# A change to a kernel

A Trainium2 kernel in raw Bass. Each change is traced through the code before it is run; then its result is given, and at the end why.

## The inputs

From the reference program:

~~~python
kernel_name = 'mk_cond_resid_d2_seqx_r2_8f828c'
~~~

The reference program's inputs, by name, type and shape:

~~~text
x: float32 [128, 128, 512]
cond_1024: float32 [128, 512]
mask_Bx1x1xS_ff0: float32 [128, 1, 1, 128]
L0_cond_c_attn_w: float32 [512, 1536]
L0_cond_c_attn_b: float32 [1536]
L0_cond_c_proj_w: float32 [512, 512]
L0_cond_c_proj_b: float32 [512]
L0_cond_uk_w: float32 [512, 512]
L0_cond_uk_b: float32 [512]
L0_cond_uv_w: float32 [512, 512]
L0_cond_uv_b: float32 [512]
L1_cond_weight: float32 [1, 512, 512, 1]
~~~

## The kernel

This version passes the check below. Parts that the changes do not touch are left out, as marked.

~~~python
from contextlib import ExitStack
import concourse.bass as bass
from concourse import mybir
ALU = mybir.AluOpType
ACT = mybir.ActivationFunctionType
F32 = mybir.dt.float32
F32R = mybir.dt.float32r
P = 128
NB = 128
PAIRS = NB // 2
E = 512
NC = E // P
HD = 32
HC = P // HD
H = E // HD
KEYS = P + 1
IMG = P
KPAD = KEYS + 1
MASK_OUT = -10000.0
LOWEST = -3.4e38
QSCALE = float(HD) ** -0.5
WSCALE = float(E) ** -0.5
EPS = 1e-8
class Pair:
    def __init__(self, k):
        self.k = k
    def at(self, d):
        return Pair(self.k + d)
    @property
    def slot(self):
        return self.k % 2
    def count(self, per, n):
        return self.k * per + n
    def dma(self, n=1):
        return (self.k // 2 + n) * 16
    def batch(self):
        return 2 * self.k
def build(nc, x, xt, condT_in, ysc_in, mask, wqkv, bqkv, wproj, bproj, ukT_in, uvT_in, uv_b, biases_in, l1T_in, out):
    x_v = x.rearrange("b s e -> s b e")
    out_v = out.rearrange("b s e -> s b e")
    vrow_dram = nc.dram_tensor("v_rows", [NB, E], F32, kind="Internal").ap()
    pblocks = [nc.dram_tensor(f"p_blocks{b}", [P, HC, H * HD], F32, kind="Internal").ap() for b in range(2)]
    with ExitStack() as ctx:
        def sb(name, shape, dt=F32):
            return ctx.enter_context(nc.sbuf_tensor(name, shape, dt))
        def sem(name):
            return ctx.enter_context(nc.semaphore(name))
# ... lines 48 to 60 left out
        dnorm = sb("dnorm", [P, NB, NC])
# ... lines 62 to 64 left out
        xb = sb("xb", [P, 2, 2, E])
# ... lines 66 to 71 left out
        S = [sb(f"S{b}", [P, H, KEYS]) for b in range(2)]
# ... lines 73 to 77 left out
        yx_hi = sb("yx_hi", [P, NC, 2, P], F32R)
        yx_lo = sb("yx_lo", [P, NC, 2, P], F32R)
# ... lines 80 to 90 left out
        att = ctx.enter_context(nc.psum_tensor("att", [P, 4, 512], F32))
        A = ctx.enter_context(nc.psum_tensor("A", [P, 2, 512], F32))
        B = ctx.enter_context(nc.psum_tensor("B", [P, 2, 512], F32))
        qbias, kbias, ukbias, uvbias = (biases[:, n, :] for n in range(4))
        def chunks_of(t):
            return t.rearrange("p (c n) -> p c n", c=NC)
# ... lines 97 to 114 left out
        ident_ready, mask_zero, k_zero = sem("ident_ready"), sem("mask_zero"), sem("k_zero")
# ... lines 116 to 124 left out
        stored = [sem(f"stored{n}") for n in range(2)]
# ... lines 126 to 129 left out
        khi_done, qhi_done, v_kept = sem("khi_done"), sem("qhi_done"), sem("v_kept")
        s_done, s_kept = sem("s_done"), sem("s_kept")
        causal_step, causal_ready = sem("causal_step"), sem("causal_ready")
        floor_done = sem("floor_done")
# ... lines 134 to 140 left out
        p_placed = [sem(f"p_placed{b}") for b in range(2)]
        turned = sem("turned")
        turned_act, turned_dve = sem("turned_act"), sem("turned_dve")
        av_done = sem("av_done")
        ahi_done, alo_done = sem("ahi_done"), sem("alo_done")
        proj_done = sem("proj_done")
        xb_done = sem("xb_done")
        x1_done = sem("x1_done")
        yx_done = sem("yx_done")
        yhi_done, ylo_done = sem("yhi_done"), sem("ylo_done")
        l1_done = sem("l1_done")
        out_done = sem("out_done")
        late = att[:, 2:4]
        y_hi, y_lo = k_hi[:, :, :, 0:P], k_lo[:, :, :, 0:P]
        def turned_bank(b, c):
            return att[:, 2 + c % 2, :]
        def turned_heads(b, c):
            return turned_bank(b, c).rearrange("p (h i q) -> p i h q", h=HC, i=HC), pT[b][:, :, HC * c:HC * c + HC, :]
        block = ctx.enter_context(nc.Block())
        def columns(unit, c):
            return unit[:, c // 2, 256 * (c % 2):256 * (c % 2) + 256]
        def run_pairs(step):
            for k in range(PAIRS):
                step(Pair(k), k > 0, k < PAIRS - 1)
        LAST = Pair(PAIRS - 1)
        ROUNDS = (range(0, 3), range(3, 6), range(6, 8))
        KIMG, VROW, VIMG, DN = range(4)
        BANKS = att[:, 0, :], A[:, 0, :], A[:, 1, :], att[:, 2, :]
        def chunked(u):
            return BANKS[u].rearrange("p (c n) -> p c n", c=NC)
        @block.sync
        def _(sp):
            def load_x(p):
                sp.dma_start(xin[:], x_v[:, bass.ds(p.batch(), 2), :]).then_inc(x_loaded, 16)
            def load_xt(p):
                sp.dma_start(xT[:].rearrange("p c b t -> p (c b t)"), xt[p.k]).then_inc(xt_loaded, 16)
            def load_mask(p):
                rows = mask[bass.ds(p.batch(), 2), 0, 0, :].partition_broadcast(P)
                sp.dma_start(maskb[:, p.slot, :, 0:P], rows).then_inc(mask_loaded[p.slot], 16)
            def load_vrow(p):
                rows = vrow_dram[bass.ds(p.batch(), 2), :].partition_broadcast(P)
                sp.dma_start(vrow[:], rows).then_inc(vrow_loaded, 16)
            w_v = wqkv.rearrange("(c p) n -> p c n", p=P)
            def load_w(m):
                for half in range(2):
                    n = slice(2 * half, 2 * half + 2)
                    sp.dma_start(w_stage[m][:, n, :], w_v[:, n, w_columns[m]]).then_inc(w_loaded[2 * m + half], 16)
# ... lines 188 to 209 left out
            def place_p(p, b):
                sp.wait_ge(blocks_done, p.count(2, b + 1))
                if p.k:
                    sp.wait_ge(p_placed[b], p.count(64, 0))
                sp.dma_start(pblocks[b], pB[b][:].rearrange("p j h q -> p j (h q)")).then_inc(p_sent[b], 16)
            def take_p(p, b):
                sp.wait_ge(p_sent[b], p.count(16, 16))
                if p.k:
                    sp.wait_ge(av_done, p.at(-1).count(2, b + 1))
                if p.k == 0:
                    sp.wait_ge(unit_done, DN + 1)
                for j in range(HC):
                    sp.dma_start(pT[b][HD * j:HD * j + HD].rearrange("a i h q -> a i (h q)"),
                                 pblocks[b][:, j, :].rearrange("(i a) f -> a i f", i=HC)).then_inc(p_placed[b], 16)
            def store(q):
                sp.wait_ge(out_done, q.count(2, 2))
                sp.dma_start(out_v[:, bass.ds(q.batch(), 2), :], xb[:, q.slot]).then_inc(stored[q.slot], 16)
            def step(p, back, ahead):
                if p.k > 1:
                    store(p.at(-2))
                if not ahead:
                    return
                if ahead:
                    if back:
                        sp.wait_ge(max_done, p.at(-1).count(2, 2))
                    load_mask(p.at(1))
                    sp.wait_ge(v_kept, p.count(2, 2))
                    load_vrow(p.at(1))
                if p.k + 2 < PAIRS:
                    sp.wait_ge(xlo_done, p.at(1).count(1, 1))
                    load_xt(p.at(2))
                place_p(p, 0)
                take_p(p, 0)
                place_p(p, 1)
                if ahead:
                    sp.wait_ge(xb_done, p.count(1, 1))
                    load_x(p.at(1))
                take_p(p, 1)
            run_pairs(step)
            store(LAST.at(-1))
            for a in range(2):
                cols = slice(2 * P * a, 2 * P * a + 2 * P)
                sp.wait_ge(out_done, LAST.count(2, a + 1))
                sp.dma_start(out_v[:, bass.ds(LAST.batch(), 2), cols],
                             xb[:, LAST.slot, :, cols]).then_inc(stored[LAST.slot], 16)
            for n in range(2):
                sp.wait_ge(stored[n], 16 * (PAIRS // 2 + (n == LAST.slot)))
        @block.gpsimd
        def _(pool):
            nc.gpsimd.memset(ident0[:], 0.0).then_inc(ident_ready, 1)
            pool.wait_ge(ident_ready, 1)
            nc.gpsimd.affine_select(out=ident[:], in_=ident0[:], compare_op=ALU.not_equal, fill=1.0, base=0,
                                    pattern=[[-1, P]], channel_multiplier=1).then_inc(ident_ready, 1)
            nc.gpsimd.memset(maskb[:, :, :, IMG:KEYS], 0.0).then_inc(mask_zero, 1)
            for t in (k_hi, k_lo):
                nc.gpsimd.memset(t[:, :, :, KEYS:KPAD].bitcast(F32), 0.0).then_inc(k_zero, 1)
            nc.gpsimd.memset(causal_scale[:], QSCALE).then_inc(causal_step, 1)
            nc.gpsimd.memset(causal_floor[:], 0.0).then_inc(causal_step, 1)
            pool.wait_ge(causal_step, 2)
# ... lines 269 to 272 left out
            def floor_mask(p):
                pool.wait_ge(mask_loaded[p.slot], p.dma())
                rows = maskb[:, p.slot, :, 0:P]
                nc.gpsimd.tensor_tensor(rows, rows, causal_floor[:].unsqueeze(1).to_broadcast([P, 2, P]),
                                        ALU.add).then_inc(floor_done, 1)
            def scale_y(q, b):
                pool.wait_ge(x1_done, q.count(2, b + 1))
                nc.gpsimd.tensor_tensor(
                    yx[:, :, b, :], xb[:, q.slot, b].rearrange("p (c l) -> p c l", c=NC),
                    ysc[:, q.batch() + b, :].unsqueeze(2).to_broadcast([P, NC, P]),
                    ALU.mult).then_inc(yx_done, 1)
            def keep_xT_lo(p):
                pool.wait_ge(xhi_done, p.count(1, 1))
                nc.gpsimd.tensor_tensor(xT_lo[:, p.slot], xT[:], xT_hi[:, p.slot].bitcast(F32),
                                        ALU.subtract).then_inc(xlo_done, 1)
            def normalize(p, b, chunks):
                pool.wait_ge(rz_done, p.count(2, b + 1))
                for c in chunks:
                    heads = slice(HC * c, HC * c + HC)
                    s = S[b][:, heads, 0:P]
                    nc.gpsimd.tensor_tensor(s, s, rz[:, b, heads].unsqueeze(2).to_broadcast([P, HC, P]),
                                            ALU.mult).then_inc(norm_done, 1)
            def add_bias(p):
                pool.wait_ge(x_loaded, p.count(16, 16))
                if p.k == 0:
                    pool.wait_ge(rows_loaded, 16 * 3)
                    pool.wait_ge(w_lo_done, 6)
                if p.k > 1:
                    pool.wait_ge(stored[p.slot], p.at(-2).dma())
                nc.gpsimd.tensor_tensor(xb[:, p.slot], xin[:],
                                        pbias[:].unsqueeze(1).to_broadcast([P, 2, E]), ALU.add).then_inc(xb_done, 1)
            keep_xT_lo(Pair(0))
            floor_mask(Pair(0))
            def square_weights():
                pool.wait_ge(ysc_loaded, 16)
                y_chunks = ysc[:].rearrange("p b c -> p c b")
                nc.gpsimd.tensor_tensor(ysq, y_chunks, y_chunks, ALU.mult).then_inc(wsq_done, 1)
                pool.wait_ge(l_loaded, 16)
                pool.wait_ge(unit_done, KIMG + 1)
                for c in range(NC):
                    nc.gpsimd.tensor_tensor(w_sq[:, c], l_stage[:, c], l_stage[:, c], ALU.mult).then_inc(wsq_done, 1)
            def refine_demod_root():
                pool.wait_ge(dn_step, 2)
                nc.gpsimd.tensor_tensor(dn_r, dn_t, dn_t, ALU.mult).then_inc(dn_newton, 1)
                pool.wait_ge(dn_newton, 1)
                nc.gpsimd.tensor_tensor(dn_r, dn_r, dn_u, ALU.mult).then_inc(dn_newton, 1)
                pool.wait_ge(dn_newton, 2)
                nc.gpsimd.tensor_scalar(dn_r, dn_r, -0.5 * WSCALE, 1.5 * WSCALE, ALU.mult, ALU.add)\
                    .then_inc(dn_newton, 1)
                pool.wait_ge(dn_newton, 3)
                nc.gpsimd.tensor_tensor(dnorm[:].rearrange("p b d -> p d b"), dn_t, dn_r,
                                        ALU.mult).then_inc(dn_newton, 1)
            square_weights()
            def step(p, back, ahead):
                if ahead:
                    keep_xT_lo(p.at(1))
                if p.k == 1:
                    refine_demod_root()
                normalize(p, 0, range(NC))
                if back:
                    scale_y(p.at(-1), 0)
                if ahead:
                    normalize(p, 1, range(0, 1))
                if back:
                    scale_y(p.at(-1), 1)
                normalize(p, 1, range(1 if ahead else 0, NC))
                if ahead:
                    floor_mask(p.at(1))
                add_bias(p)
            run_pairs(step)
            scale_y(LAST, 0)
            scale_y(LAST, 1)
        @block.scalar
        def _(act):
            def keep_xT_hi(p):
                act.wait_ge(xt_loaded, p.count(16, 16))
                if p.k > 1:
                    act.wait_ge(v_done, p.at(-2).count(2, 2))
                nc.scalar.activation(xT_hi[:, p.slot], xT[:], ACT.Copy).then_inc(xhi_done, 1)
            def keep_q_hi(p, half):
                act.wait_ge(q_done, p.count(2, half + 1))
                for c in range(2 * half, 2 * half + 2):
                    last = nc.scalar.activation(qc_hi[:, c, :], columns(B, c), ACT.Identity, bias=qbias[:, c:c + 1])
                last.then_inc(qhi_done, 1)
            def keep_k_hi(p):
                act.wait_ge(k_done, p.count(1, 1))
                for c in range(NC):
                    nc.scalar.activation(k_hi[:, c, :, 0:P],
                                         columns(A, c).rearrange("p (b t) -> p b t", b=2), ACT.Identity,
                                         bias=kbias[:, c:c + 1])
                nc.scalar.activation(k_hi[:, :, :, IMG].rearrange("p c b -> p b c"),
                                     kimgT[:, bass.ds(p.batch(), 2), :], ACT.Copy).then_inc(khi_done, 1)
            def exps(p, b, heads):
                if heads[0] == 0:
                    act.wait_ge(max_done, p.count(2, b + 1))
                for h in heads:
                    last = nc.scalar.activation(S[b][:, h, :], S[b][:, h, :], ACT.Exp, bias=nmax[:, b, h:h + 1],
                                                accum_out=zsum[:, b, h:h + 1])
                if h == H - 1:
                    last.then_inc(exp_done, 1)
            def keep_yx_hi(q, b, hi=yx_hi):
                act.wait_ge(yx_done, q.count(2, b + 1))
                nc.scalar.activation(hi[:, :, b], yx[:, :, b], ACT.Copy).then_inc(yhi_done, 1)
            def keep_image(u, dst, bias):
                act.wait_ge(unit_done, u + 1)
                for c in range(NC):
                    last = nc.scalar.activation(dst[:, :, c], chunked(u)[:, c, :], ACT.Identity,
                                                bias=bias[:, c:c + 1])
                last.then_inc(unit_kept, 1)
            def keep_w_hi(m):
                for half in range(2):
                    n = slice(2 * half, 2 * half + 2)
                    act.wait_ge(w_loaded[2 * m + half], 16)
                    nc.scalar.activation(w_hi[:, n, w_columns[m]], w_stage[m][:, n, :], ACT.Copy)\
                        .then_inc(w_hi_done, 1)
            def keep_wp_hi(half):
                n = slice(2 * half, 2 * half + 2)
                act.wait_ge(wp_loaded, 16)
                nc.scalar.activation(wp_hi[:, n, :], wp_stage[:, n, :], ACT.Copy).then_inc(wp_hi_done, 1)
            def keep_l_hi(half):
                n = slice(2 * half, 2 * half + 2)
                act.wait_ge(l_loaded, 16)
                nc.scalar.activation(l_hi[:, n], l_stage[:, n], ACT.Copy).then_inc(l_hi_done, 1)
# ... lines 396 to 401 left out
            act.wait_ge(unit_kept, 1)
            keep_k_hi(Pair(0))
            keep_wp_hi(0)
            keep_q_hi(Pair(0), 0)
            keep_wp_hi(1)
            keep_q_hi(Pair(0), 1)
            def step(p, back, ahead):
                if ahead:
                    keep_xT_hi(p.at(1))
                if not back:
                    keep_l_hi(0)
                    keep_l_hi(1)
                cuts = (12, H) if ahead else (6, 12)
                exps(p, 0, range(0, cuts[0]))
                if back:
                    keep_aT_hi(p.at(-1), 0)
                exps(p, 0, range(cuts[0], cuts[1]))
                if back:
                    keep_aT_hi(p.at(-1), 1)
                if not ahead:
                    exps(p, 0, range(cuts[1], H))
                if not back:
                    keep_image(VIMG, vimgT, uvbias)
                exps(p, 1, range(H))
                if not back:
                    act.wait_ge(dn_step, 1)
                    nc.scalar.activation(dn_r, dn_u, ACT.Sqrt).then_inc(dn_root, 1)
                if back:
                    keep_yx_hi(p.at(-1), 0)
                if ahead:
                    keep_k_hi(p.at(1))
                if back:
                    keep_yx_hi(p.at(-1), 1)
                if ahead:
                    keep_q_hi(p.at(1), 0)
                    keep_q_hi(p.at(1), 1)
            def keep_aT_hi(p, b):
                act.wait_ge(av_done, p.count(2, b + 1))
                for c in range(NC):
                    last = nc.scalar.activation(aT_hi[:, b, c, :], att[:, b, P * c:P * c + P], ACT.Identity,
                                                bias=vimgT[:, p.batch() + b, c:c + 1])
                last.then_inc(ahi_done, 1)
            def keep_turned(b, c):
                act.wait_ge(turned, NC * b + c + 1)
                src, dst = turned_heads(b, c)
                nc.scalar.activation(dst, src, ACT.Copy).then_inc(turned_act, 1)
            run_pairs(step)
            keep_turned(1, 0)
            keep_aT_hi(LAST, 0)
            keep_turned(1, 2)
            keep_aT_hi(LAST, 1)
            keep_yx_hi(LAST, 0, y_hi)
            keep_yx_hi(LAST, 1, y_hi)
        @block.vector
        def _(dve):
            def splits_low(out_ap, in_ap, hi_ap):
                return nc.vector.tensor_tensor(out_ap, in_ap, hi_ap.bitcast(F32), ALU.subtract)
            def keep_k_lo(p):
                dve.wait_ge(khi_done, p.count(1, 1))
                for c in range(NC):
                    nc.vector.scalar_tensor_tensor(
                        out=k_lo[:, c, :, 0:P], in0=columns(A, c).rearrange("p (b t) -> p b t", b=2),
                        scalar=kbias[:, c:c + 1], in1=k_hi[:, c, :, 0:P].bitcast(F32), op0=ALU.add, op1=ALU.subtract)
                nc.vector.tensor_tensor(
                    k_lo[:, :, :, IMG].rearrange("p c b -> p b c"),
                    kimgT[:, bass.ds(p.batch(), 2), :], k_hi[:, :, :, IMG].bitcast(F32).rearrange("p c b -> p b c"),
                    ALU.subtract).then_inc(klo_done, 1)
            def keep_q_lo(p, half):
                dve.wait_ge(qhi_done, p.count(2, half + 1))
                for c in range(2 * half, 2 * half + 2):
                    last = nc.vector.scalar_tensor_tensor(
                        out=qc_lo[:, c, :], in0=columns(B, c), scalar=qbias[:, c:c + 1],
                        in1=qc_hi[:, c, :].bitcast(F32), op0=ALU.add, op1=ALU.subtract)
                last.then_inc(qlo_done, 1)
            def keep_v(p, b):
                dve.wait_ge(vrow_loaded, p.count(16, 16))
                dve.wait_ge(v_done, p.count(2, b + 1))
                nc.vector.tensor_tensor(v[:, p.slot, b, :], B[:, b, :], vrow[:, b, :], ALU.add).then_inc(v_kept, 1)
            def keep_scores(p, r):
                units = ROUNDS[r]
                dve.wait_ge(s_done, p.count(3, r + 1))
                if p.k == 0:
                    dve.wait_ge(causal_ready, 2)
                for b in range(2):
                    kept = [n for n in units if n // NC == b]
# ... lines 487 to 491 left out
                    nc.vector.tensor_tensor(
                        S[b][:, heads, :].rearrange("p (c j) k -> p j c k", j=HC), scores[:, :, :, 0:KEYS],
                        causal_scale[:].unsqueeze(1).unsqueeze(1).to_broadcast([P, HC, len(kept), KEYS]),
                        ALU.mult).then_inc(s_kept, len(kept))
            def row_max(p, b, h0, h1):
                dve.wait_ge(floor_done, p.count(1, 1))
                dve.wait_ge(s_kept, p.count(8, NC * b + (h1 + HC - 1) // HC))
                for h in range(h0, h1):
                    last = nc.vector.tensor_tensor_reduce(
                        out=S[b][:, h, :], in0=S[b][:, h, :], in1=maskb[:, p.slot, b, :], scale=1.0, scalar=LOWEST,
                        op0=ALU.add, op1=ALU.max, accum_out=pmax[:, b, h:h + 1])
                if h1 < H:
                    return
                last.then_inc(rowmax_done, 1)
                dve.wait_ge(rowmax_done, p.count(2, b + 1))
                nc.vector.tensor_scalar(nmax[:, b, :], pmax[:, b, :], -1.0, None, ALU.mult).then_inc(max_done, 1)
            def invert_sum(p, b):
                dve.wait_ge(exp_done, p.count(2, b + 1))
                nc.vector.reciprocal(rz[:, b, :], zsum[:, b, :]).then_inc(rz_done, 1)
            def transpose_blocks(p, b):
                dve.wait_ge(norm_done, p.count(8, 4 * b + 4))
                if p.k:
                    dve.wait_ge(p_sent[b], p.count(16, 0))
                nc.vector.transpose(pB[b][:].rearrange("p j h q -> p h j q"), S[b][:, :, 0:P]).then_inc(blocks_done, 1)
            def first_residual(q, b):
                if b == 0:
                    dve.wait_ge(xb_done, q.count(1, 1))
                dve.wait_ge(proj_done, q.count(2, b + 1))
                nc.vector.tensor_tensor(xb[:, q.slot, b], B[:, b, :], xb[:, q.slot, b], ALU.add).then_inc(x1_done, 1)
            def keep_yx_lo(q, b, hi=yx_hi, lo=yx_lo):
                dve.wait_ge(yhi_done, q.count(2, b + 1))
                splits_low(lo[:, :, b], yx[:, :, b], hi[:, :, b]).then_inc(ylo_done, 1)
            def keep_turned(b, c):
                dve.wait_ge(turned, NC * b + c + 1)
                src, dst = turned_heads(b, c)
                nc.vector.tensor_copy(dst, src).then_inc(turned_dve, 1)
            def demodulate(q, unit):
                for a in range(2):
                    dve.wait_ge(l1_done, q.count(2, a + 1))
                    for d in range(2 * a, 2 * a + 2):
                        for b in range(2):
                            x1 = xb[:, q.slot, b, P * d:P * d + P]
                            last = nc.vector.scalar_tensor_tensor(
                                out=x1, in0=columns(unit, d)[:, P * b:P * b + P],
                                scalar=dnorm[:, q.batch() + b, d:d + 1], in1=x1, op0=ALU.mult, op1=ALU.add)
                    last.then_inc(out_done, 1)
            def keep_aT_lo(p, b):
                dve.wait_ge(ahi_done, p.count(2, b + 1))
                for c in range(NC):
                    last = nc.vector.scalar_tensor_tensor(
                        out=aT_lo[:, b, c, :], in0=att[:, b, P * c:P * c + P],
                        scalar=vimgT[:, p.batch() + b, c:c + 1], in1=aT_hi[:, b, c, :].bitcast(F32),
                        op0=ALU.add, op1=ALU.subtract)
                last.then_inc(alo_done, 1)
            def keep_w_lo(m):
                for half in range(2):
                    n = slice(2 * half, 2 * half + 2)
                    dve.wait_ge(w_hi_done, 2 * m + half + 1)
                    splits_low(w_lo[:, n, w_columns[m]], w_stage[m][:, n, :],
                               w_hi[:, n, w_columns[m]]).then_inc(w_lo_done, 1)
            def keep_wp_lo(half):
                n = slice(2 * half, 2 * half + 2)
                dve.wait_ge(wp_hi_done, half + 1)
                splits_low(wp_lo[:, n, :], wp_stage[:, n, :], wp_hi[:, n, :]).then_inc(wp_lo_done, 1)
            def keep_l_lo(half):
                n = slice(2 * half, 2 * half + 2)
                dve.wait_ge(l_hi_done, half + 1)
                splits_low(l_lo[:, n], l_stage[:, n], l_hi[:, n]).then_inc(l_lo_done, 1)
            def make_vrow():
                dve.wait_ge(unit_done, VROW + 1)
                dve.wait_ge(vrow_ready, 1)
                nc.vector.tensor_tensor(vrow_st, vb_bc, BANKS[VROW], ALU.subtract).then_inc(vrow_ready, 1)
            keep_w_lo(0)
            keep_w_lo(1)
# ... lines 566 to 570 left out
            keep_q_lo(Pair(0), 1)
            dve.wait_ge(rows_loaded, 16 * 3)
            nc.vector.tensor_tensor(vb_bc, vb_bc, uvb_bc, ALU.subtract).then_inc(vrow_ready, 1)
            def take_demod_sum():
                dve.wait_ge(unit_done, DN + 1)
                nc.vector.tensor_scalar(dn_u, chunked(DN), WSCALE * WSCALE, EPS, ALU.mult, ALU.add)\
                    .then_inc(dn_step, 1)
            def invert_demod_root():
                dve.wait_ge(dn_root, 1)
                nc.vector.reciprocal(dn_t, dn_r).then_inc(dn_step, 1)
            def first_step(p):
                keep_scores(p, 0)
# ... lines 583 to 592 left out
                keep_v(p, 1)
                dve.wait_ge(wsq_done, 1 + NC)
                transpose_blocks(p, 0)
                take_demod_sum()
# ... lines 597 to 602 left out
            def step(p, back, ahead):
                if not back:
                    return first_step(p)
                keep_scores(p, 0)
                row_max(p, 0, 0, 6)
                keep_scores(p, 1)
                row_max(p, 0, 6, H)
                keep_scores(p, 2)
                row_max(p, 1, 0, H)
                if not ahead:
                    return last_step(p)
                keep_v(p, 0)
                if back:
                    keep_aT_lo(p.at(-1), 0)
                invert_sum(p, 0)
                if back:
                    keep_v(p, 1)
                    keep_aT_lo(p.at(-1), 1)
                    first_residual(p.at(-1), 0)
                transpose_blocks(p, 0)
                if back:
                    first_residual(p.at(-1), 1)
                invert_sum(p, 1)
                if back:
                    keep_yx_lo(p.at(-1), 0)
                if ahead:
                    keep_k_lo(p.at(1))
                if back:
                    keep_yx_lo(p.at(-1), 1)
                if ahead:
                    keep_q_lo(p.at(1), 0)
                    keep_q_lo(p.at(1), 1)
                transpose_blocks(p, 1)
                if p.k == 1:
                    dve.wait_ge(dn_newton, 4)
                demodulate(p.at(-1), A)
            def last_step(p):
                keep_v(p, 0)
                keep_aT_lo(p.at(-1), 0)
                keep_v(p, 1)
                invert_sum(p, 0)
                keep_aT_lo(p.at(-1), 1)
                first_residual(p.at(-1), 0)
                first_residual(p.at(-1), 1)
                keep_turned(0, 0)
                keep_turned(0, 1)
                invert_sum(p, 1)
                keep_turned(0, 2)
                keep_turned(0, 3)
                keep_turned(1, 1)
                keep_aT_lo(p, 0)
                keep_turned(1, 3)
                keep_yx_lo(p.at(-1), 0)
                keep_yx_lo(p.at(-1), 1)
                keep_aT_lo(p, 1)
                first_residual(p, 0)
                first_residual(p, 1)
                keep_yx_lo(p, 0, y_hi, y_lo)
                keep_yx_lo(p, 1, y_hi, y_lo)
                demodulate(p.at(-1), A)
                demodulate(p, late)
            run_pairs(step)
        @block.tensor
        def _(pe):
            def transpose(out_ap, in_ap):
                return nc.tensor.transpose(out_ap, in_ap, ident[:])
            def three_products(out_ap, lhs_rhs_pairs):
                n = len(lhs_rhs_pairs)
                for i, ((l_h, l_l), (r_h, r_l)) in enumerate(lhs_rhs_pairs):
                    nc.tensor.matmul(out_ap, l_h, r_h, start=(i == 0), stop=False)
                    nc.tensor.matmul(out_ap, l_h, r_l, start=False, stop=False)
                    last = nc.tensor.matmul(out_ap, l_l, r_h, start=False, stop=(i == n - 1))
                return last
            def x_moving(p, n):
                return tuple(t[:, p.slot, n].rearrange("p b t -> p (b t)") for t in (xT_hi, xT_lo))
            def project_k(p, half):
                pe.wait_ge(xlo_done, p.count(1, 1))
                if p.k > 0:
                    pe.wait_ge(klo_done, p.at(-1).count(1, 1))
                if p.k > 2:
                    pe.wait_ge(out_done, p.at(-3).count(2, 2))
                for c in range(2 * half, 2 * half + 2):
                    w = slice(E + P * c, E + P * c + P)
                    last = three_products(columns(A, c), [((w_hi[:, n, w], w_lo[:, n, w]), x_moving(p, n))
                                                          for n in range(NC)])
                if half:
                    last.then_inc(k_done, 1)
            def project_q(p, back):
                for c in range(NC):
                    if p.k > 1 and c % 2 == 0:
                        pe.wait_ge(x1_done, p.at(-2).count(2, c // 2 + 1))
                    w = slice(P * c, P * c + P)
                    last = three_products(columns(B, c), [((w_hi[:, n, w], w_lo[:, n, w]), x_moving(p, n))
                                                          for n in range(NC)])
                    if c % 2:
                        last.then_inc(q_done, 1)
            def project_v(p):
                for b in range(2):
                    pe.wait_ge(qlo_done, p.count(2, b + 1))
                    for n in range(NC):
                        x_h, x_l, w_h, w_l = xT_hi[:, p.slot, n, b, :], xT_lo[:, p.slot, n, b, :], w_hi[:, n, 2 * E:], w_lo[:, n, 2 * E:]
                        for m, (left, right) in enumerate(((x_h, w_h), (x_h, w_l), (x_l, w_h))):
                            last = nc.tensor.matmul(B[:, b, :], left, right, start=(n == m == 0),
                                                    stop=(n == NC - 1 and m == 2))
                            if n == NC - 1 and m == 2:
                                last.then_inc(v_done, 1)
                            yield
            def scores_and_v(p, back):
                v_steps = project_v(p)
                pe.wait_ge(qlo_done, p.count(2, 2))
                pe.wait_ge(klo_done, p.count(1, 1))
                if not back:
                    pe.wait_ge(k_zero, 2)
                if p.k > 1:
                    pe.wait_ge(alo_done, p.at(-2).count(2, 2))
                for r, units in enumerate(ROUNDS):
                    if r:
                        pe.wait_ge(s_kept, p.count(8, units[0]))
                    for n in units:
                        b, c, at = n // NC, n % NC, n - units[0]
                        to = slice(KPAD * at, KPAD * at + KPAD)
                        for m, (q, k) in enumerate(((q_hi, k_hi), (q_hi, k_lo), (q_lo, k_hi))):
                            for j in range(HC):
                                rows = slice(HD * j, HD * j + HD)
                                last = nc.tensor.matmul(att[:, j, to], q[rows, c, b, :], k[rows, c, b, :],
                                                        start=(m == 0), stop=(m == 2))
                    last.then_inc(s_done, 1)
                    for _ in range(8):
                        next(v_steps, None)
            def attend(p, b):
                if p.k == LAST.k:
                    pe.wait_ge(turned_dve, NC + 2 * b)
                    if b:
                        pe.wait_ge(turned_act, 2)
                else:
                    pe.wait_ge(p_placed[b], p.count(64, 64))
                for h in range(H):
                    c, j = h // HC, h % HC
                    last = nc.tensor.matmul(att[HD * j:HD * j + HD, b, P * c:P * c + P],
                                            v[:, p.slot, b, HD * h:HD * h + HD], pT[b][:, :, h, :],
                                            start=True, stop=True)
                last.then_inc(av_done, 1)
            def project_out(q, b):
                pe.wait_ge(alo_done, q.count(2, b + 1))
                last = three_products(B[:, b, :], [((aT_hi[:, b, n, :], aT_lo[:, b, n, :]),
                                                    (wp_hi[:, n, :], wp_lo[:, n, :])) for n in range(NC)])
                last.then_inc(proj_done, 1)
            def modulated(q, unit, hi=yx_hi, lo=yx_lo):
                pe.wait_ge(ylo_done, q.count(2, 2))
                for d in range(NC):
                    last = three_products(columns(unit, d), [
                        ((l_hi[:, c, d, :], l_lo[:, c, d, :]),
                         (hi[:, c], lo[:, c])) for c in range(NC)])
                    if d % 2:
                        last.then_inc(l1_done, 1)
            def image(u, uT):
                for o in range(NC):
                    for n in range(NC):
                        last = nc.tensor.matmul(chunked(u)[:, o, :], uT[:, n, P * o:P * o + P],
                                                condT[:, n, :], start=(n == 0), stop=(n == NC - 1))
                last.then_inc(unit_done, 1)
            pe.wait_ge(cond_loaded, 16)
            pe.wait_ge(uk_loaded, 16)
            image(KIMG, ukT)
            pe.wait_ge(w_lo_done, 2)
            for half in range(2):
# ... lines 769 to 772 left out
            def image_values():
                pe.wait_ge(uv_loaded, 16)
                for n in range(NC):
                    last = nc.tensor.matmul(BANKS[VROW], condT[:, n, :], uvT[:, n, :], start=(n == 0), stop=(n == NC - 1))
                last.then_inc(unit_done, 1)
                image(VIMG, uvT)
            def demod_sums(p):
                pe.wait_ge(s_kept, p.count(8, 8))
                pe.wait_ge(wsq_done, 1 + NC)
                for d in range(NC):
                    for c in range(NC):
                        last = nc.tensor.matmul(chunked(DN)[:, d, :], w_sq[:, c, d, :], ysq[:, c, :],
                                                start=(c == 0), stop=(c == NC - 1))
                last.then_inc(unit_done, 1)
            def step(p, back, ahead):
                scores_and_v(p, back)
                if not back:
                    image_values()
                    demod_sums(p)
                    pe.wait_ge(vrow_ready, 2)
                    pe.wait_ge(unit_kept, 2)
                if ahead:
                    project_k(p.at(1), 0)
                pe.wait_ge(s_kept, p.count(8, 8))
                if back:
                    for b in range(2):
                        attend(p.at(-1), b)
                if ahead:
                    project_k(p.at(1), 1)
                if p.k == 1:
                    pe.wait_ge(wp_lo_done, 2)
                    pe.wait_ge(l_lo_done, 2)
                for b in range(2):
                    pe.wait_ge(v_kept, p.count(2, b + 1))
                    if back:
                        project_out(p.at(-1), b)
                if ahead:
                    project_q(p.at(1), back)
                    pe.wait_ge(klo_done, p.at(1).count(1, 1))
                if not back:
                    pe.wait_ge(dn_step, 1)
                if back and ahead:
                    modulated(p.at(-1), A)
            def turn_p(p, b):
                for c in range(NC):
                    pe.wait_ge(norm_done, p.count(8, NC * b + c + 1))
                    if b and c == 2:
                        pe.wait_ge(turned_act, 1)
                    elif b or c >= 2:
                        pe.wait_ge(turned_dve, NC + 1 if b and c == 3 else NC * b + c - 1)
                    for j in range(HC):
                        last = transpose(turned_bank(b, c)[:, P * j:P * j + P], S[b][:, HC * c + j, 0:P])
                    last.then_inc(turned, 1)
            run_pairs(step)
            pe.wait_ge(ident_ready, 2)
            turn_p(LAST, 0)
            pe.wait_ge(alo_done, LAST.at(-1).count(2, 2))
            attend(LAST, 0)
            turn_p(LAST, 1)
            attend(LAST, 1)
            pe.wait_ge(x1_done, LAST.at(-1).count(2, 2))
            for b in range(2):
                project_out(LAST, b)
            modulated(LAST.at(-1), A)
            modulated(LAST, late, y_hi, y_lo)
def _laid_out(inputs):
    import numpy as _np
    def chunks(w):
        return w.reshape(NC, P, -1).transpose(1, 0, 2)
    x, cond = inputs['x'], inputs['cond_1024']
    bqkv, uv_b = inputs['L0_cond_c_attn_b'], inputs['L0_cond_uv_b']
    arrays = dict(
        x=x, xt=x.reshape(PAIRS, 2, P, NC, P).transpose(0, 4, 3, 1, 2).reshape(PAIRS, P, NC * 2 * P),
        condT=chunks(cond.T), ysc=cond.reshape(NB, P, NC).transpose(1, 0, 2),
        mask=inputs['mask_Bx1x1xS_ff0'], wqkv=inputs['L0_cond_c_attn_w'], bqkv=bqkv,
        wproj=inputs['L0_cond_c_proj_w'], bproj=inputs['L0_cond_c_proj_b'],
        ukT=chunks(inputs['L0_cond_uk_w'].T), uvT=chunks(inputs['L0_cond_uv_w'].T), uv_b=uv_b,
        biases=_np.concatenate([b.reshape(NC, P).T for b in (bqkv[0:E], bqkv[E:2 * E], inputs['L0_cond_uk_b'], uv_b)],
                               axis=1),
        l1T=inputs['L1_cond_weight'].reshape(P, NC, P, NC).transpose(2, 3, 1, 0))
    return {name: _np.ascontiguousarray(a) for name, a in arrays.items()}
def kernel(**inputs):
    import numpy as _np
# ... lines 856 to 860 left out
    for name, a in _laid_out({n: _np.asarray(a) for n, a in inputs.items()}).items():
        arrays[f"in_{name}"] = a
        args.append(nc.dram_tensor(f"in_{name}", a.shape, _mybir.dt.from_np(a.dtype), kind="ExternalInput").ap())
    args.append(nc.dram_tensor("out_0", (NB, P, E), _mybir.dt.float32, kind="ExternalOutput").ap())
# ... lines 865 to 868 left out
~~~

## The check

Each version is built for the chip and then run in the instruction-level simulator with its race detector on. The run must end, and the outputs must be finite and agree with the reference within bounds. A version can fail by a data race, a semaphore race, a deadlock, NaN or inf, wrong values, a read of memory that it has not written, or a refusal by the build. The simulator fills memory that was never written with NaN and refuses most reads of bytes that still belong to an earlier tile.

## Change 1, to the kernel above

~~~diff
--- before.py
+++ after.py
@@ -150,7 +150,7 @@
         yhi_done, ylo_done = sem("yhi_done"), sem("ylo_done")
         l1_done = sem("l1_done")
         out_done = sem("out_done")
-        late = att[:, 2:4]
+        late = att[:, :, 0:2 * P]
         y_hi, y_lo = k_hi[:, :, :, 0:P], k_lo[:, :, :, 0:P]
         def turned_bank(b, c):
             return att[:, 2 + c % 2, :]
@@ -158,6 +158,8 @@
             return turned_bank(b, c).rearrange("p (h i q) -> p i h q", h=HC, i=HC), pT[b][:, :, HC * c:HC * c + HC, :]
         block = ctx.enter_context(nc.Block())
         def columns(unit, c):
+            if unit is late:
+                return late[:, c, :]
             return unit[:, c // 2, 256 * (c % 2):256 * (c % 2) + 256]
         def run_pairs(step):
             for k in range(PAIRS):
@@ -247,13 +249,12 @@
                 take_p(p, 1)
             run_pairs(step)
             store(LAST.at(-1))
-            for a in range(2):
-                cols = slice(2 * P * a, 2 * P * a + 2 * P)
-                sp.wait_ge(out_done, LAST.count(2, a + 1))
+            for n, cols in ((2, slice(0, 2 * P)), (3, slice(2 * P, 3 * P)), (4, slice(3 * P, E))):
+                sp.wait_ge(out_done, LAST.count(2, n))
                 sp.dma_start(out_v[:, bass.ds(LAST.batch(), 2), cols],
                              xb[:, LAST.slot, :, cols]).then_inc(stored[LAST.slot], 16)
             for n in range(2):
-                sp.wait_ge(stored[n], 16 * (PAIRS // 2 + (n == LAST.slot)))
+                sp.wait_ge(stored[n], 16 * (PAIRS // 2 + 2 * (n == LAST.slot)))
         @block.gpsimd
         def _(pool):
             nc.gpsimd.memset(ident0[:], 0.0).then_inc(ident_ready, 1)
@@ -333,9 +334,11 @@
                     scale_y(p.at(-1), 0)
                 if ahead:
                     normalize(p, 1, range(0, 1))
-                if back:
+                if back and ahead:
                     scale_y(p.at(-1), 1)
                 normalize(p, 1, range(1 if ahead else 0, NC))
+                if not ahead:
+                    scale_y(p.at(-1), 1)
                 if ahead:
                     floor_mask(p.at(1))
                 add_bias(p)
@@ -411,15 +414,14 @@
                 if not back:
                     keep_l_hi(0)
                     keep_l_hi(1)
-                cuts = (12, H) if ahead else (6, 12)
-                exps(p, 0, range(0, cuts[0]))
+                if not ahead:
+                    return last_step(p)
+                exps(p, 0, range(0, 12))
                 if back:
                     keep_aT_hi(p.at(-1), 0)
-                exps(p, 0, range(cuts[0], cuts[1]))
+                exps(p, 0, range(12, H))
                 if back:
                     keep_aT_hi(p.at(-1), 1)
-                if not ahead:
-                    exps(p, 0, range(cuts[1], H))
                 if not back:
                     keep_image(VIMG, vimgT, uvbias)
                 exps(p, 1, range(H))
@@ -445,13 +447,22 @@
                 act.wait_ge(turned, NC * b + c + 1)
                 src, dst = turned_heads(b, c)
                 nc.scalar.activation(dst, src, ACT.Copy).then_inc(turned_act, 1)
+            def last_step(p):
+                exps(p, 0, range(0, 6))
+                keep_aT_hi(p.at(-1), 0)
+                exps(p, 0, range(6, H))
+                exps(p, 1, range(0, 3))
+                keep_aT_hi(p.at(-1), 1)
+                exps(p, 1, range(3, H))
+                keep_yx_hi(p.at(-1), 0)
+                keep_turned(1, 0)
+                keep_aT_hi(p, 0)
+                keep_turned(1, 2)
+                keep_yx_hi(p.at(-1), 1)
+                keep_aT_hi(p, 1)
+                keep_yx_hi(p, 0, y_hi)
+                keep_yx_hi(p, 1, y_hi)
             run_pairs(step)
-            keep_turned(1, 0)
-            keep_aT_hi(LAST, 0)
-            keep_turned(1, 2)
-            keep_aT_hi(LAST, 1)
-            keep_yx_hi(LAST, 0, y_hi)
-            keep_yx_hi(LAST, 1, y_hi)
         @block.vector
         def _(dve):
             def splits_low(out_ap, in_ap, hi_ap):
@@ -525,16 +536,19 @@
                 dve.wait_ge(turned, NC * b + c + 1)
                 src, dst = turned_heads(b, c)
                 nc.vector.tensor_copy(dst, src).then_inc(turned_dve, 1)
-            def demodulate(q, unit):
-                for a in range(2):
-                    dve.wait_ge(l1_done, q.count(2, a + 1))
-                    for d in range(2 * a, 2 * a + 2):
-                        for b in range(2):
-                            x1 = xb[:, q.slot, b, P * d:P * d + P]
-                            last = nc.vector.scalar_tensor_tensor(
-                                out=x1, in0=columns(unit, d)[:, P * b:P * b + P],
-                                scalar=dnorm[:, q.batch() + b, d:d + 1], in1=x1, op0=ALU.mult, op1=ALU.add)
-                    last.then_inc(out_done, 1)
+            def demodulate(q, unit, halves=range(2), each=False):
+                for d in [2 * a + i for a in halves for i in range(2)]:
+                    if each:
+                        dve.wait_ge(l1_done, q.count(2, d + 1))
+                    elif d % 2 == 0:
+                        dve.wait_ge(l1_done, q.count(2, d // 2 + 1))
+                    for b in range(2):
+                        x1 = xb[:, q.slot, b, P * d:P * d + P]
+                        last = nc.vector.scalar_tensor_tensor(
+                            out=x1, in0=columns(unit, d)[:, P * b:P * b + P],
+                            scalar=dnorm[:, q.batch() + b, d:d + 1], in1=x1, op0=ALU.mult, op1=ALU.add)
+                    if each or d % 2:
+                        last.then_inc(out_done, 1)
             def keep_aT_lo(p, b):
                 dve.wait_ge(ahi_done, p.count(2, b + 1))
                 for c in range(NC):
@@ -635,32 +649,36 @@
                 transpose_blocks(p, 1)
                 if p.k == 1:
                     dve.wait_ge(dn_newton, 4)
-                demodulate(p.at(-1), A)
+                if p.at(1).k < LAST.k:
+                    demodulate(p.at(-1), A)
             def last_step(p):
                 keep_v(p, 0)
                 keep_aT_lo(p.at(-1), 0)
                 keep_v(p, 1)
+                demodulate(p.at(-2), A, range(0, 1))
                 invert_sum(p, 0)
+                demodulate(p.at(-2), A, range(1, 2))
                 keep_aT_lo(p.at(-1), 1)
                 first_residual(p.at(-1), 0)
-                first_residual(p.at(-1), 1)
                 keep_turned(0, 0)
                 keep_turned(0, 1)
                 invert_sum(p, 1)
                 keep_turned(0, 2)
                 keep_turned(0, 3)
+                first_residual(p.at(-1), 1)
                 keep_turned(1, 1)
                 keep_aT_lo(p, 0)
                 keep_turned(1, 3)
                 keep_yx_lo(p.at(-1), 0)
                 keep_yx_lo(p.at(-1), 1)
+                first_residual(p, 0)
                 keep_aT_lo(p, 1)
-                first_residual(p, 0)
+                keep_yx_lo(p, 0, y_hi, y_lo)
+                demodulate(p.at(-1), A, range(0, 1))
                 first_residual(p, 1)
-                keep_yx_lo(p, 0, y_hi, y_lo)
                 keep_yx_lo(p, 1, y_hi, y_lo)
-                demodulate(p.at(-1), A)
-                demodulate(p, late)
+                demodulate(p.at(-1), A, range(1, 2))
+                demodulate(p, late, each=True)
             run_pairs(step)
         @block.tensor
         def _(pe):
@@ -747,13 +765,13 @@
                 last = three_products(B[:, b, :], [((aT_hi[:, b, n, :], aT_lo[:, b, n, :]),
                                                     (wp_hi[:, n, :], wp_lo[:, n, :])) for n in range(NC)])
                 last.then_inc(proj_done, 1)
-            def modulated(q, unit, hi=yx_hi, lo=yx_lo):
+            def modulated(q, unit, hi=yx_hi, lo=yx_lo, chunks=range(NC)):
                 pe.wait_ge(ylo_done, q.count(2, 2))
-                for d in range(NC):
+                for d in chunks:
                     last = three_products(columns(unit, d), [
                         ((l_hi[:, c, d, :], l_lo[:, c, d, :]),
                          (hi[:, c], lo[:, c])) for c in range(NC)])
-                    if d % 2:
+                    if d % 2 or q.k == LAST.k:
                         last.then_inc(l1_done, 1)
             def image(u, uT):
                 for o in range(NC):
@@ -786,6 +804,8 @@
                 last.then_inc(unit_done, 1)
             def step(p, back, ahead):
                 scores_and_v(p, back)
+                if not ahead:
+                    return last_step(p)
                 if not back:
                     image_values()
                     demod_sums(p)
@@ -811,7 +831,7 @@
                     pe.wait_ge(klo_done, p.at(1).count(1, 1))
                 if not back:
                     pe.wait_ge(dn_step, 1)
-                if back and ahead:
+                if back and p.at(1).k < LAST.k:
                     modulated(p.at(-1), A)
             def turn_p(p, b):
                 for c in range(NC):
@@ -823,18 +843,27 @@
                     for j in range(HC):
                         last = transpose(turned_bank(b, c)[:, P * j:P * j + P], S[b][:, HC * c + j, 0:P])
                     last.then_inc(turned, 1)
+            def last_step(p):
+                before = p.at(-1)
+                pe.wait_ge(s_kept, p.count(8, 8))
+                attend(before, 0)
+                modulated(p.at(-2), A)
+                attend(before, 1)
+                pe.wait_ge(v_kept, p.count(2, 2))
+                project_out(before, 0)
+                turn_p(p, 0)
+                project_out(before, 1)
+                attend(p, 0)
+                turn_p(p, 1)
+                pe.wait_ge(x1_done, before.count(2, 2))
+                project_out(p, 0)
+                attend(p, 1)
+                pe.wait_ge(out_done, p.at(-2).count(2, 2))
+                modulated(before, A, chunks=range(0, 2))
+                project_out(p, 1)
+                modulated(before, A, chunks=range(2, NC))
+                modulated(p, late, y_hi, y_lo)
             run_pairs(step)
-            pe.wait_ge(ident_ready, 2)
-            turn_p(LAST, 0)
-            pe.wait_ge(alo_done, LAST.at(-1).count(2, 2))
-            attend(LAST, 0)
-            turn_p(LAST, 1)
-            attend(LAST, 1)
-            pe.wait_ge(x1_done, LAST.at(-1).count(2, 2))
-            for b in range(2):
-                project_out(LAST, b)
-            modulated(LAST.at(-1), A)
-            modulated(LAST, late, y_hi, y_lo)
 def _laid_out(inputs):
     import numpy as _np
     def chunks(w):
~~~

### Trace

1. The diff in order.
- `late` becomes `att[:, :, 0:2 * P]`: four half banks instead of two full ones. `columns` gains a branch for `late`.
- SP tail: three final stores, waiting on `out_done` with n = 2, 3, 4. The final `stored` count changes.
- Pool: at the last pair, `scale_y(62, 1)` moves behind `normalize(63, 1)`.
- ACT: a new `last_step` replaces the cuts and the tail.
- DVE: `demodulate` gains `halves` and `each`. Step 62 skips its `demodulate`, and `last_step` is reordered.
- PE: `modulated` gains `chunks` and more `l1_done` increments. A new `last_step` replaces the tail, and the `ident_ready` and `alo_done` waits go.

2. Which pairs are modulated? PE has `if back and p.at(1).k < LAST.k: modulated(p.at(-1), A)`. With LAST.k = 63, steps 1..61 run pairs 0..60; step 62 skips. `last_step` runs `p.at(-2)` = 61, then 62 in two chunk ranges, then 63 on `late`. DVE uses the same guard, so 0..60 are in steps, then 61, 62 and 63. Each pair appears once, in the same order on both engines.

3. `l1_done` values. Pairs 0..62 give two each. Pair 61 reaches 123 and 124. Pair 62 increments at d=1 (125) and d=3 (126). Pair 63 increments at every d, 127..130. The waits are 123 and 124 for pair 61, 125 and 126 for pair 62, and `q.count(2, d + 1)` = 127..130 for pair 63. All agree.

4. `out_done` and `stored`. Pair 63 increments per d: 127..130. SP waits `LAST.count(2, n)` = 128, 129, 130 for columns 0:256, 256:384, 384:512, which are d = 0 and 1, d = 2, d = 3. Slot 1 receives 31 stores for pairs 1..61 plus 3, so 34; the wait is 16 * (32 + 2). Slot 0 receives 32. Counts match.

5. Legality of `late`. `late[:, c, :]` is [P, 256], as before, starting a bank. `unit is late` compares the one object passed by both `demodulate(p, late, each=True)` and `modulated(p, late, ...)`. Each group lies in one bank, and its `start` clears only that bank, where no other group is open.

6. Who last reads the four banks before `modulated(63, late)`? Banks 0 and 1 are read by `keep_aT_hi/lo(63, b)`, banks 2 and 3 by `keep_turned`. The write waits `ylo_done` 128 from `keep_yx_lo(63, 1)`, after `keep_aT_lo(63, 1)` and the DVE turns. ACT's turns precede `keep_yx_hi(63, 1)`, on which that DVE instruction waits. While DVE reads bank d, PE is on a later bank. The Trainium skill's PSUM page makes two engines in one bank and quadrant an error; here they are apart.

7. Can the new orders deadlock? PE after scores: attend(62,0) needs `s_kept` 512 and SP's placement. modulated(61) needs `ylo_done` 124 from DVE step 62. attend(62,1) follows, then `v_kept` 128.
DVE: keep_v(63,0), aT_lo(62,0) (ACT's aT_hi(62,0) on `av_done` 125), keep_v(63,1), demodulate(61,0), invert_sum(63,0) (`exp_done` 127), demodulate(61,1), aT_lo(62,1). ACT reaches aT_hi(62,1) after exps needing only `max_done`. None waits on a later item.

8. Next stretch. project_out(62,0) has `alo_done` 125, so first_residual(62,0) gives `x1_done` 125. turn_p(63,0) follows `norm_done`, from Pool after `rz_done` 127. c=2 and c=3 wait `turned_dve` 1 and 2, given by DVE's (0,0) and (0,1). DVE's invert_sum(63,1) needs exps(63,1), which ACT finishes before its yx_hi(62,0). project_out(62,1) has `alo_done` 126; attend(63,0) waits `turned_dve` 4, from DVE's (0,3).

9. turn_p(63,1) waits `turned_dve` 3, 4, `turned_act` 1, `turned_dve` 5. ACT's keep_turned(1,0) stands behind yx_hi(62,0), needing Pool's scale_y(62,0), needing `x1_done` 125: already given. Pool then normalizes b=1. DVE's first_residual(62,1) needs `proj_done` 126, issued before attend(63,0). DVE (1,1) gives 5, so c=3 proceeds.

10. Tail. ACT's aT_hi(63,0) has `av_done` 127, so `alo_done` 127 lets project_out(63,0) run. attend(63,1) needs `turned_dve` 6 and `turned_act` 2, both before any wait on it. `ylo_done` 126 needs yx_hi(62,1), which needs scale_y(62,1) with `x1_done` 126: given. first_residual(63,0) needs `xb_done` 64; Pool's add_bias(63) waits `stored[1]` 31*16, SP's store(61), which waits `out_done` 124 from demodulate(61,1). Then aT_lo(63,1), project_out(63,1), first_residual(63,1), both yx_lo(63), then `late`. No cycle remains.

11. Does modulated(61), moved later, meet overwritten operands? keep_yx_hi(62,0) writes `yx_hi` after `yx_done` 125, after `x1_done` 125, which DVE issues behind demodulate(61,1) on `l1_done` 124. All matmuls of pair 61 are done. As to A itself, scores of 63 waited `klo_done` 64, closing the reads of project_k(63); project_k(63) had waited `out_done` 122.

12. A and B reuse. modulated(62) waits `out_done` 124, so A is read out. DVE reads A bank 0 at 125 while PE writes B bank 1 or A bank 1. B bank 0 for project_out(63,0) waits `x1_done` 126, covering both residuals of 62; project_out(63,1) inherits that.

13. Buffers `yx`, `aT`, `pT`. scale_y(63,0) follows `x1_done` 127, issued after both keep_yx_lo(62). aT_hi(63,b) waits attend(63,b), behind project_out(62,b) on PE, whose MATMULs the skill's TensorE page says complete in program order. keep_turned writes `pT` after turns queued behind attend(62,b). The removed `alo_done` 126 wait is repeated in project_out(62,1), ahead of attend(63,0), so banks 0 and 1 are free.

14. Removed `pe.wait_ge(ident_ready, 2)`: who orders `ident` before the transposes? affine_select writes it at Pool's start; turn_p waits `norm_done` 505 upward, incremented by Pool instructions far behind. The skill's GPSIMD page warns that consecutive Pool instructions are no barrier between cores, but each core takes its share in order and an instruction completes only when all eight are done. A completed normalize therefore implies a completed affine_select. The wait is redundant.

15. `xb` and k aliases. demodulate(61) writes slot 1 before store(61), and add_bias(63) waits that store. `y_hi` is written after `yx_done` 127, behind PE's scores of 63, which are the last readers of `k_hi`. ACT's exps(63,1,0:3) still takes the `max_done` wait because heads[0] is 0.

16. Forecast: no count, bank or ordering fault appears, and the engine sequences advance to the end. The riskiest new access is the transposes' read of `ident` without its own wait, closed by `pe.wait_ge(norm_done, p.count(8, NC * b + c + 1))`. Next is the widened `late`, closed by `pe.wait_ge(ylo_done, q.count(2, 2))`. A pass is expected.

Verdict before the run: it passes the check (chance of passing: 88 in 100).

### Result

The version passed the check.

## Why change 1 passed

A near version failed with a data race:

~~~text
PsumBankConflict: PSUM bank conflict (core 0): DVE READ(att) and the earlier PE WRITE(att) both use PSUM bank 2, partitions 0-31, and nothing orders them: the earlier instruction is PE instruction #20540 and engine DVE is only synchronized with PE instructions through #20528.
Prior Instruction I-36275 :  PE Matmult out=[dt.float32@att_set+1280:[[2048, 128], [1, 256]]] in=[dt.float32r@k_hi_set+780:[[1040, 128], [130, 2], [1, 128]], dt.float32r@l_lo_set+1664:[[2048, 128], [1, 128]]] start_tensor_calc=False stop_tensor_calc=True tile_size=(128, 128) tile_position=(0, 0)  update:S[l1_done]++1
[cut]
~~~

From that version to this one:

~~~diff
--- before.py
+++ after.py
@@ -151,5 +151,5 @@
         l1_done = sem("l1_done")
         out_done = sem("out_done")
-        late = att[:, 2:4]
+        late = att[:, :, 0:2 * P]
         y_hi, y_lo = k_hi[:, :, :, 0:P], k_lo[:, :, :, 0:P]
         def turned_bank(b, c):
@@ -159,4 +159,6 @@
         block = ctx.enter_context(nc.Block())
         def columns(unit, c):
+            if unit is late:
+                return late[:, c, :]
             return unit[:, c // 2, 256 * (c % 2):256 * (c % 2) + 256]
         def run_pairs(step):
~~~

`demodulate(p, late, each=True)` now starts DVE on chunk d at `l1_done` 127 + d, while PE goes straight on to chunk d+1. This is safe only if consecutive chunks lie in different PSUM banks. The deciding lines are `late = att[:, :, 0:2 * P]` and `return late[:, c, :]`: chunk d occupies 256 columns of bank d alone.

The near version differs only in lacking these lines. Its `late = att[:, 2:4]`, through the general `columns`, put d=0 and d=1 both in bank 2. The message's PE write at `att_set+1280` is element 2·512 + 256, which is d=1. PE #20540 is that chunk's last matmul, with `l1_done` as its update. DVE was synchronized only through #20528, twelve matmuls earlier (4 chunks × 3 products), the end of d=0. The DVE read is thus very likely that of d=0.

The rule, two engines in one bank and quadrant unordered, comes from the message, and the Trainium skill's PSUM page agrees. In the kernel before the change, `if d % 2:` released `late` a whole bank at a time, which protected the shared bank.

Earlier readers of all four banks are closed by `pe.wait_ge(ylo_done, q.count(2, 2))`.

On a chip. No chip run of this version is shown, and a pass in the simulator leaves that open.

The trace in hindsight. The forecast was right. Steps 5 and 6 decided it: each group in its own bank, and "PE is on a later bank" while DVE reads bank d.

Step 10 is false in its order "project_out(63,1), first_residual(63,1), both yx_lo(63)". DVE issues `keep_yx_lo(p, 0, y_hi, y_lo)`, then `demodulate(p.at(-1), A, range(0, 1))`, before `first_residual(p, 1)`. No cycle arises, since `l1_done` 125 is issued on PE before `project_out(p, 1)`.

Step 16 is incomplete in "the widened `late`, closed by" the `ylo_done` wait: that does close the earlier readers of the added banks, but the bank-per-chunk lines close the overlap that `each=True` opens. The other counts recompute. The pass settles, in the simulator, the doubts over the dropped `ident_ready` wait and deadlock.

To carry over. When a change releases matmul results to another engine per chunk instead of per PSUM bank, check that the chunk being read and every chunk that may be written without waiting for that read lie in different banks or quadrants, and not merely in different columns.
